# A change to a kernel

A Trainium2 kernel in raw Bass. Each change is traced through the code before it is run; then its result is given, and at the end why.

## The inputs

From the reference program:

~~~python
kernel_name = 'mk_cond_resid_d4_seqx_r4_7bdc89'
~~~

The reference program's inputs, by name, type and shape:

~~~text
x: float32 [128, 64, 1024]
itok_B_8_3872: int32 [128]
itok_B_3_7: int32 [128]
itok_B_4_50: int32 [128]
itok_B_0_31: int32 [128]
L0_cond_log_dt: float32 [64]
L0_cond_C: float32 [64, 64, 2]
L0_cond_log_A_real: float32 [64, 64]
L0_cond_A_imag: float32 [64, 64]
L0_cond_D: float32 [64]
L1_cond_A: float32 [8, 1024, 16]
L1_cond_B: float32 [8, 16, 1024]
L2_cond_A: float32 [64, 1024, 16]
L2_cond_B: float32 [64, 16, 1024]
L3_cond_weights: float32 [32, 64, 64]
L3_cond_biases: float32 [32, 1, 64]
~~~

## The kernel

This version passes the check below. Parts that the changes do not touch are left out, as marked.

~~~python
from contextlib import ExitStack
import concourse.bass as bass
from concourse import mybir
F32 = mybir.dt.float32
F16 = mybir.dt.float16
I32 = mybir.dt.int32
U8 = mybir.dt.uint8
ALU = mybir.AluOpType
ACT = mybir.ActivationFunctionType
P = 128
B = 128
H = 64
L = 1024
J = L // P
N = 64
R = 16
N1, N2, NS = 8, 64, 32
Q = B // 2
# ... lines 19 to 24 stand in the diff
MAGIC = 12582912.0
LOG2E = 1.4426950408889634
LN2_HI, LN2_LO = 0.693359375, -2.12194440e-4
TURN = 6.2831853071795865
TWO_PI = 6.283185
PI_2 = 1.5707963267948966
class Storage:
    pass
def storage(nc, ctx):
# ... lines 34 to 45 stand in the diff
    m.iwh = sb("iwh", [P, Q, P], F16)
    m.iwl = sb("iwl", [P, Q, P], F16)
    m.g_pairs = sb("g_pairs", [64, Q, 2, R], F32)
    m.own = sb("own", [P, 2, H], F32)
    m.own_g = sb("own_g", [64, 2, R], F32)
    m.mask = sb("mask", [P, L], U8)
    m.ident = sb("ident", [P, P], F32)
    m.eye2 = sb("eye2", [P, H], F32)
    m.x1h = sb("x1h", [P, U, L], F16)
    m.x1l = sb("x1l", [P, U, L], F16)
    m.bsel = sb("bsel", [P, 2, 4, 2, J, R], F16)
    m.asel = sb("asel", [P, U, L], F16)
    m.outt = sb("outt", [P, 2, L], F32)
    m.ids = sb("ids", [P, 4, B], I32)
    m.sel_ids = sb("sel_ids", [1, Q, 2, 2], I32)
    m.idx_a = sb("idx_a", [P, Q], I32)
    m.idx_g = sb("idx_g", [P, Q], I32)
    m.idx_w = sb("idx_w", [P, Q], I32)
    m.idx_now = sb("idx_now", [P, U, 2], I32)
    m.bias_t = sb("bias_t", [P, Q], F32)
    m.zh = sb("zh", [P, 64], F16)
    m.zl = sb("zl", [P, 64], F16)
    m.qt = sb("qt", [64, P], F32)
    m.mp = sb("mp", [64, 2, 2, 64], F32)
    m.qh = sb("qh", [P, 2, P], F16)
    m.ql = sb("ql", [64, 2, P], F16)
    m.wnow = sb("wnow", [P, 2, H], F32)
    m.wboth = sb("wboth", [P, 2, P], F32)
# ... lines 74 to 80 stand in the diff
    m.x_loaded = [sem(f"x_loaded{u}") for u in range(U)]
    m.toep_loaded = [sem(f"toep_loaded{u}") for u in range(U)]
    m.k_rest_stored = sem("k_rest_stored")
    m.x1_loaded = [sem(f"x1_loaded{u}") for u in range(U)]
# ... lines 85 to 87 left out
def transposed_a(m):
    return m.asel[:, 0:2, :], m.asel[:, 2:4, :].rearrange("p s (j n) -> p s j n", j=J)
def by_adapter(turned):
    return turned.rearrange("p j (a r) -> p a j r", r=R)
# ... lines 92 to 99 stand in the diff
    ps, ident = m.ps, m.ident
    V, S, PE = nc.vector, nc.scalar, nc.tensor
    with ExitStack() as ctx:
        def sb(name, shape, dt):
            return ctx.enter_context(nc.sbuf_tensor(name, shape, dt))
        def sem(name):
            return ctx.enter_context(nc.semaphore(name))
        logs = sb("logs", [H, 72], F32)
        aim = sb("aim", [H, N], F32)
        cri = sb("cri", [H, N, 2], F32)
        work = sb("work", [H, 19, 72], F32)
        pow2 = sb("pow2", [H, 72], I32)
# ... lines 112 to 118 stand in the diff
        onehot = sb("onehot", [NS, B], F32)
        idf = m.idf
        lenc = sb("lenc", [P, 1], I32)
        lenf = sb("lenf", [P, 1], F32)
        coli = sb("coli", [P, 4], I32)
        colf = m.colf
        cols = sb("cols", [P, 12], F32)
        def halves(t):
            f = t.rearrange("p a b -> p (a b)").bitcast(F32)
            return f[:, 0:H * TC], f[:, H * TC:2 * H * TC]
        turns_v, turns_u = halves(m.iwh[:])
        decay_v, decay_u = halves(m.iwl[:])
        sin_u = m.x1h[:].rearrange("p a b -> p (a b)").bitcast(F32)
        cos_u = m.x1l[:].rearrange("p a b -> p (a b)").bitcast(F32)
        rounded_v = m.bt[:, N1:N1 + 16, :, :, :].rearrange("p a s j r -> p (a s j r)").bitcast(F32)
        a1f = m.outt[:, 0, :]
# ... lines 135 to 142 stand in the diff
        def blocks(k):
            return ps[:, k:k + 2, :].rearrange("p s (j n) -> p (s j) n", n=P)
        logs_loaded, aim_loaded, c_loaded, d_loaded = (sem(n) for n in ("logs_loaded", "aim_loaded", "c_loaded", "d_loaded"))
        ids_loaded = sem("ids_loaded")
# ... lines 147 to 155 left out
        par_ready = sem("par_ready")
        products = sem("products")
# ... lines 158 to 162 left out
        uv_ready = sem("uv_ready")
        k_done = sem("k_done")
        khl_ready = sem("khl_ready")
        k_stored = sem("k_stored")
# ... lines 167 to 170 left out
        b_high, b_low, a_high, a_low = sem("b_high"), sem("b_low"), sem("a_high"), sem("a_low")
# ... lines 172 to 174 left out
        with nc.Block() as block:
            @block.sync
            def _(sp):
                sp.dma_start(logs[:, 0:64], log_A_real).then_inc(logs_loaded, 16)
                sp.dma_start(logs[:, 64:65], log_dt.rearrange("(h o) -> h o", o=1)).then_inc(logs_loaded, 16)
                sp.dma_start(aim[:], A_imag).then_inc(aim_loaded, 16)
                sp.dma_start(cri[:], C).then_inc(c_loaded, 16)
                sp.dma_start(nat_a.rearrange("p (a n) -> p a n", a=8), A1.rearrange("a (p k) r -> p a (k r)", k=J)).then_inc(a_loaded, 16)
# ... lines 183 to 189 stand in the diff
                sp.dma_start(biases[:], bias.rearrange("s o d -> s (o d)")).then_inc(bias_loaded, 16)
# ... lines 191 to 214 stand in the diff
            def _(gp):
                gp.memset(k0add[:], 0.0).then_inc(k0_cleared, 1)
                gp.memset(ident[:], 0.0).then_inc(const_made, 1)
                gp.wait_ge(const_made, 1)
                gp.affine_select(out=ident[:], in_=ident[:], compare_op=ALU.not_equal, fill=1.0, base=0,
                                 pattern=[[-1, P]], channel_multiplier=1).then_inc(const_made, 1)
                gp.iota(iota_i, pattern=[[1, L]], base=0, channel_multiplier=0).then_inc(iota_made, 1)
                gp.iota(coli[:, 0:1], pattern=[[0, 1]], base=0, channel_multiplier=1).then_inc(const_made, 1)
                gp.memset(zeros[:], 0.0).then_inc(const_made, 1)
                gp.wait_ge(a_loaded, 16)
                gp.tensor_copy(by_k.rearrange("p (k a r) -> p k a r", k=J, a=8),
                               nat_a.rearrange("p (a k r) -> p k a r", a=8, k=J)).then_inc(a_ordered, 1)
                gp.wait_ge(par_ready, 1)
                for dst, s in ((decay_v, 0), (decay_u, 1)):
                    gp.tensor_tensor(over_h(dst), par[:, 0, :].unsqueeze(2).broadcast_to([P, H, TC]),
                                     step[:, s, :].unsqueeze(1).broadcast_to([P, H, TC]), ALU.mult).then_inc(products, 1)
# ... lines 231 to 234 left out
            def _(act):
                act.wait_ge(angle_ready, 1)
                S.activation(work[:, 10, 0:64], work[:, 9, 0:64], ACT.Sin, scale=TWO_PI).then_inc(sine_ready, 1)
                S.activation(work[:, 11, 0:64], work[:, 9, 0:64], ACT.Sin, scale=TWO_PI / 2).then_inc(sine_ready, 1)
                act.wait_ge(b_turned, 1)
                S.activation(m.bt[:, 0:N1, 0, :, :], by_adapter(blocks(2)), ACT.Copy).then_inc(b_high, 1)
                act.wait_ge(a_turned, 1)
                S.activation(at[:, 0, :].rearrange("p (t k) -> p t k", k=J),
                             blocks(4).rearrange("p k t -> p t k"), ACT.Copy, scale=A_SCALE).then_inc(a_high, 1)
                act.wait_ge(products, 1)
                S.activation(decay_v, decay_v, ACT.Exp).then_inc(decays, 1)
                act.wait_ge(turns_u_ready, 1)
                S.activation(cos_u, turns_u, ACT.Abs).then_inc(abs_u_ready, 1)
                act.wait_ge(products, 2)
                S.activation(decay_u, decay_u, ACT.Exp).then_inc(decays, 1)
                S.activation(sin_u, turns_u, ACT.Sin, scale=-TWO_PI).then_inc(trig_s, 1)
                act.wait_ge(abs_u_ready, 1)
                S.activation(cos_u, cos_u, ACT.Sin, scale=-TWO_PI, bias=cols[:, 2:3]).then_inc(trig_c, 1)
                act.wait_ge(turns_v_ready, 1)
                S.activation(turns_v, turns_v, ACT.Sin, scale=-TWO_PI, bias=cols[:, 1:2]).then_inc(trig_v, 1)
                act.wait_ge(a1_back, 1)
                S.activation(a1c[:, 0, :, :], blocks(6), ACT.Copy, scale=A_SCALE).then_inc(a1_high, 1)
            @block.tensor
            def _(pe):
                pe.wait_ge(const_made, 2)
                pe.wait_ge(b_loaded, 16)
                for j in range(J):
                    last = PE.transpose(blocks(2)[:, j, :], nat_b[:, j * P:(j + 1) * P], ident[:])
                last.then_inc(b_turned, 1)
                pe.wait_ge(a_ordered, 1)
                for k in range(J):
                    last = PE.transpose(blocks(4)[:, k, :], by_k[:, k * P:(k + 1) * P], ident[:])
# ... lines 267 to 280 stand in the diff
                for j in range(J):
                    last = PE.transpose(blocks(6)[:, j, :], a1f[:, j * P:(j + 1) * P], ident[:])
# ... lines 283 to 290 stand in the diff
            def _(dve):
                steps = [0]
                def step_of(ins):
                    ins.then_inc(dve_step, 1)
                    steps[0] += 1
                def settle():
                    dve.wait_ge(dve_step, steps[0])
                def link(ins):
                    step_of(ins)
                    settle()
                def t(n, w=64):
                    return work[:, n, 0:w]
                def exp_parts(src, w):
                    k, r, e = t(0, w), t(1, w), t(2, w)
                    link(V.tensor_scalar(k, src, LOG2E, MAGIC, ALU.mult, ALU.add))
                    link(V.tensor_scalar(k, k, MAGIC, -126.0, ALU.subtract, ALU.max))
                    step_of(V.tensor_scalar(pow2[:, 0:w], k, 127.0, 8388608.0, ALU.add, ALU.mult))
                    link(V.scalar_tensor_tensor(r, k, -LN2_HI, src, ALU.mult, ALU.add))
                    step_of(V.tensor_copy(t(3, w), pow2[:, 0:w].bitcast(F32)))
                    link(V.scalar_tensor_tensor(r, k, -LN2_LO, r, ALU.mult, ALU.add))
                    link(V.tensor_scalar(e, r, 1 / 5040, None, ALU.mult))
                    for c in (1 / 720, 1 / 120, 1 / 24, 1 / 6, 1 / 2, 1.0):
                        link(V.scalar_tensor_tensor(e, e, c, r, ALU.add, ALU.mult))
# ... lines 314 to 319 left out
                step_of(V.tensor_scalar(step[:, 0, :], iota_t[:, 0:TC], -1.0, TC - 1.0, ALU.mult, ALU.add))
                dve.wait_ge(logs_loaded, 32)
                exp_parts(logs[:, 0:65], 65)
                link(V.scalar_tensor_tensor(t(4, 65), t(2, 65), 1.0, t(3, 65), ALU.add, ALU.mult))
# ... lines 324 to 332 left out
                step_of(V.tensor_scalar(t(8), t(7), MAGIC, None, ALU.subtract))
                link(V.reciprocal(t(17), t(17)))
                V.tensor_tensor(t(9), t(6), t(8), ALU.subtract).then_inc(angle_ready, 1)
                for half in (slice(0, 64), slice(64, 128)):
                    step_of(V.tensor_copy(packed[:, 0, half], t(5)))
                    step_of(V.tensor_copy(packed[:, 1, half], t(6)))
                exp_parts(t(5), 64)
                link(V.tensor_tensor(t(0), t(2), t(3), ALU.mult))
                link(V.scalar_tensor_tensor(t(1), t(3), -1.0, t(0), ALU.add, ALU.add))
                dve.wait_ge(sine_ready, 2)
                step_of(V.tensor_tensor(t(8), t(11), t(11), ALU.mult))
                link(V.tensor_scalar(t(2), t(1), 1.0, None, ALU.add))
# ... lines 345 to 348 left out
                link(V.scalar_tensor_tensor(t(12), t(8), -2.0, t(1), ALU.mult, ALU.add))
                step_of(V.tensor_tensor(t(2), t(12), nar, ALU.mult))
                link(V.tensor_tensor(t(16), t(12), aim[:], ALU.mult))
                step_of(V.tensor_tensor(t(13), t(3), t(2), ALU.subtract))
                link(V.tensor_tensor(t(14), t(15), t(16), ALU.add))
# ... lines 354 to 360 left out
                link(V.tensor_tensor(t(3), ci, t(13), ALU.mult))
                step_of(V.tensor_tensor(packed[:, 2, 0:64], t(0), t(1), ALU.subtract))
                step_of(V.scalar_tensor_tensor(packed[:, 2, 64:128], t(2), -1.0, t(3), ALU.mult, ALU.subtract))
                step_of(V.tensor_tensor(packed[:, 3, 0:64], t(2), t(3), ALU.add))
# ... lines 365 to 371 stand in the diff
                                         step[:, s, :].unsqueeze(1).broadcast_to([P, H, TC]), ALU.mult))
                product(turns_u, 1)
                link(V.tensor_scalar(cos_u, turns_u, MAGIC, None, ALU.add))
                V.scalar_tensor_tensor(turns_u, cos_u, MAGIC, turns_u, ALU.subtract, ALU.subtract).then_inc(turns_u_ready, 1)
                product(turns_v, 0)
                link(V.tensor_scalar(rounded_v, turns_v, MAGIC, None, ALU.add))
                link(V.scalar_tensor_tensor(turns_v, rounded_v, MAGIC, turns_v, ALU.subtract, ALU.subtract))
                V.scalar_tensor_tensor(turns_v[0:64, :], turns_v[0:64, :], -1.0, turns_v[0:64, :], ALU.mult, ALU.max).then_inc(turns_v_ready, 1)
                dve.wait_ge(turns_v_ready, 1)
                for half in range(2):
                    hs = slice(half * H // 2, (half + 1) * H // 2)
                    cut = slice(half * H // 2 * TC, (half + 1) * H // 2 * TC)
                    def coefficient(n):
                        return par[:, n, hs].unsqueeze(2).broadcast_to([P, H // 2, TC])
                    if half == 0:
                        dve.wait_ge(trig_s, 1)
                    step_of(V.tensor_tensor(over_h(sin_u)[:, hs, :], over_h(sin_u)[:, hs, :], coefficient(3), ALU.mult))
                    if half == 0:
                        dve.wait_ge(trig_c, 1)
                    link(V.tensor_tensor(over_h(cos_u)[:, hs, :], over_h(cos_u)[:, hs, :], coefficient(2), ALU.mult))
# ... lines 392 to 398 stand in the diff
                turned = blocks(4).rearrange("p k t -> p t k")
                V.tensor_copy(a1f.rearrange("p (t k) -> p t k", k=J), turned).then_inc(a1_copied, 1)
# ... lines 401 to 413 stand in the diff
                V.tensor_tensor(khl[:, 1, :], kf, khl[:, 0, :], ALU.subtract).then_inc(khl_ready, 1)
                dve.wait_ge(a1_high, 1)
                V.scalar_tensor_tensor(a1c[:, 1, :, :], blocks(6), A_SCALE, a1c[:, 0, :, :], ALU.mult, ALU.subtract).then_inc(a1_low, 1)
# ... lines 417 to 419 left out
                step_of(V.tensor_scalar(coli[:, 1:2], coli[:, 0:1], 4, 1, ALU.logical_shift_right, ALU.bitwise_and))
                step_of(V.tensor_scalar(coli[:, 2:3], coli[:, 0:1], 15, None, ALU.bitwise_and))
                link(V.tensor_scalar(coli[:, 3:4], coli[:, 0:1], 6, None, ALU.logical_shift_right))
                step_of(V.tensor_scalar(m.mask[:], iota_t, lenf[:, 0:1], None, ALU.is_lt))
# ... lines 424 to 430 stand in the diff
    ps, ident = m.ps, m.ident
    V, S, PE, GP = nc.vector, nc.scalar, nc.tensor, nc.gpsimd
    TURNS = H // U
    with ExitStack() as ctx:
        def sem(name):
            return ctx.enter_context(nc.semaphore(name))
        tmp = ctx.enter_context(nc.sbuf_tensor("tmp", [P, 2, Q], F32))
        cols = ctx.enter_context(nc.sbuf_tensor("row_cols", [P, 10], F32))
        row_step, rows_ready = sem("row_step"), sem("rows_ready")
        x1_stored = [sem(f"x1_stored{u}") for u in range(U)]
# ... lines 441 to 447 stand in the diff
        held_gather = sem("held_gather")
        w_gathered = [sem(f"w_gathered{u}") for u in range(2)]
        g_gathered = [sem(f"g_gathered{u}") for u in range(2)]
# ... lines 451 to 457 left out
        b_high, b_low, a_high, a_low = sem("b_high"), sem("b_low"), sem("a_high"), sem("a_low")
        a_stored, g_done, g_out_ready, g_stored = sem("a_stored"), sem("g_done"), sem("g_out_ready"), sem("g_stored")
        nat_b = natural_b(m)
        nat_a = m.outt[:, 0, :]
# ... lines 462 to 472 stand in the diff
                body(i, group=True, next_group=True)
            body(G - 1, group=True)
            with eng.Fori(G, TURNS - 1) as i:
                body(i)
            body(TURNS - 1, last=True)
        with nc.Block() as block:
            @block.sync
            def _(sp):
                def load_x(h, u):
                    sp.dma_start(m.xt[:, u, :], x[:, bass.ds(h, 1), :].rearrange("b o t -> b (o t)")).then_inc(m.x_loaded[u], 16)
# ... lines 483 to 488 stand in the diff
                            v = (u + 3) % U
                            if not (first and u == 0):
                                sp.wait_ge(x1_stored[v], 16 * (i + (1 if u else 0)))
                            load_x(h + 3, v)
                            load_toeplitz(m, sp, h + 3, v)
                        if next_group and u == 2:
                            if group:
                                sp.wait_ge(b_turned, i)
# ... lines 497 to 503 stand in the diff
                        sp.dma_start(rows[:, bass.ds((i - 1) * 8, 8), :], g_out.rearrange("p (a r) -> p a r", r=R)).then_inc(g_stored, 16)
                        sp.dma_start(group_rows(m)[bass.ds(i * P, P), :, :], at).then_inc(a_stored, 16)
                def load_group(g):
                    sp.dma_start(nat_b, B2.rearrange("a r t -> (a r) t")[bass.ds((g - 1) * P, P), :]).then_inc(b_loaded, 16)
                    sp.dma_start(nat_a.rearrange("p (a n) -> p a n", a=8),
                                 A2.rearrange("a (p k) r -> p a (k r)", k=J)[:, bass.ds((g - 1) * 8, 8), :]).then_inc(a_loaded, 16)
# ... lines 510 to 516 left out
            def _(gp):
                w_src = W.rearrange("s c d -> (s c) d")
                def gather_w(q, v):
                    GP.tensor_copy(m.idx_now[:, v, 0:1], m.idx_w[:, bass.ds(q, 1)]).then_inc(idx_copied, 1)
                    gp.wait_ge(idx_copied, q + 1)
                    gp.sem_inc(held_gather, 1)
                    gp.indirect_dma_start(m.wnow[:, v, :], None, w_src,
                                          bass.IndirectOffsetOnAxis(ap=m.idx_now[:, v, 0:1], axis=0)).then_inc(w_gathered[v], 16)
                def keep_w(i, first=False, last=False):
                    for u in range(U):
# ... lines 527 to 532 left out
                        GP.tensor_tensor(m.wnow[:, v, :], m.wnow[:, v, :], m.eye2[:], ALU.add).then_inc(w_plus, 1)
                        gp.wait_ge(w_plus, q + 1)
                        both = m.wboth[:, v, :]
# ... lines 536 to 538 left out
                        high = m.iwh[:, bass.ds(q, 1), :].rearrange("p o d -> p (o d)")
                        GP.tensor_copy(high, both).then_inc(w_high, 1)
                        gp.wait_ge(w_high, q + 1)
                        GP.tensor_tensor(m.iwl[:, bass.ds(q, 1), :].rearrange("p o d -> p (o d)"), both, high,
                                         ALU.subtract).then_inc(w_low, 1)
                def gather_g(q, v):
                    GP.tensor_copy(m.idx_now[:, v, 1:2], m.idx_g[:, bass.ds(q, 1)]).then_inc(idx_copied, 1)
                    gp.wait_ge(idx_copied, Q + q + 1)
                    gp.sem_inc(held_gather, 1)
                    gp.indirect_dma_start(m.gnow[:, v, :], None, m.g_rows,
                                          bass.IndirectOffsetOnAxis(ap=m.idx_now[0:64, v, 1:2], axis=0)).then_inc(g_gathered[v], 16)
                def keep_g(i, first=False, last=False):
                    for u in range(U):
# ... lines 552 to 557 left out
                        GP.tensor_tensor(m.g_pairs[:, bass.ds(q, 1), :, :].rearrange("p o b r -> p (o b) r"),
                                         m.gnow[:, v:v + 1, :].broadcast_to([64, 2, R]), m.own_g[:], ALU.mult).then_inc(g_kept, 1)
# ... lines 560 to 569 left out
                gp.wait_ge(w_low, Q)
                gp.wait_ge(g_kept, Q)
            @block.scalar
            def _(act):
                def body(i, first=False, last=False, group=False, next_group=False):
                    for u in range(U):
                        h = i * U + u
# ... lines 577 to 582 stand in the diff
                            S.activation(by_k.rearrange("p (k a r) -> p k a r", k=J, a=8),
                                         nat_a.rearrange("p (a k r) -> p k a r", a=8, k=J), ACT.Copy).then_inc(a_ordered, 1)
                        if group and u == 1:
                            act.wait_ge(b_turned, i)
                            S.activation(m.bt[:, bass.ds(i * 8, 8), 0, :, :], by_adapter(group_turned), ACT.Copy).then_inc(b_high, 1)
                        if group and u == 2:
                            act.wait_ge(a_turned, i)
                            act.wait_ge(a_stored, 16 * i - 16)
                            S.activation(at[:, 0, :].rearrange("p (t k) -> p t k", k=J),
                                         group_turned.rearrange("p k t -> p t k"), ACT.Copy, scale=A_SCALE).then_inc(a_high, 1)
                        if group and u == 3:
                            act.wait_ge(g_done, i)
                            act.wait_ge(g_stored, 16 * i - 16)
                            S.activation(g_out, group_g, ACT.Copy, scale=1 / A_SCALE).then_inc(g_out_ready, 1)
                turns(act, body)
            @block.vector
            def _(dve):
                def selection_rows():
                    steps = [0]
                    def step_of(ins):
                        ins.then_inc(row_step, 1)
                        steps[0] += 1
                    def settle():
                        dve.wait_ge(row_step, steps[0])
                    def link(ins):
                        step_of(ins)
                        settle()
# ... lines 610 to 612 left out
                    step_of(V.tensor_scalar(col(3), lf, -1.0, 1.0, ALU.mult, ALU.add))
                    step_of(V.tensor_scalar(col(5), lf, float(R), None, ALU.mult))
                    step_of(V.scalar_tensor_tensor(col(9), sf, -64.0, pf, ALU.mult, ALU.add))
                    link(V.scalar_tensor_tensor(col(6), sf, float((N1 + N2) * R), rf, ALU.mult, ALU.add))
                    step_of(V.tensor_scalar(col(4), col(3), float(R), None, ALU.mult))
                    step_of(V.scalar_tensor_tensor(col(6), lf, float(N1 * R), col(6), ALU.mult, ALU.add))
                    step_of(V.tensor_scalar(col(7), col(3), float(R * N2), None, ALU.mult))
                    link(V.scalar_tensor_tensor(col(8), col(3), float(N2), lf, ALU.mult, ALU.add))
                    link(V.tensor_tensor(col(8), col(8), rf, ALU.mult))
                    link(V.scalar_tensor_tensor(col(8), lf, float(GROW), col(8), ALU.mult, ALU.add))
                    pair = m.idf[:].rearrange("p n (q b) -> p n b q", b=2)
                    for k in range(4):
                        rows, b = slice(32 * k, 32 * k + 32), k % 2
                        step_of(V.tensor_scalar(tmp[rows, 0, :], pair[rows, 1, b, :], col(4, rows), col(6, rows), ALU.mult, ALU.add))
                        step_of(V.tensor_scalar(tmp[rows, 1, :], pair[rows, 1, b, :], col(7, rows), col(8, rows), ALU.mult, ALU.add))
                    settle()
                    for k in range(4):
                        rows, b = slice(32 * k, 32 * k + 32), k % 2
                        step_of(V.scalar_tensor_tensor(m.idx_a[rows, :], pair[rows, 2, b, :], col(5, rows), tmp[rows, 0, :], ALU.mult, ALU.add))
                        step_of(V.scalar_tensor_tensor(m.idx_g[rows, :], pair[rows, 2, b, :], col(3, rows), tmp[rows, 1, :], ALU.mult, ALU.add))
# ... lines 633 to 635 left out
                    for b in range(2):
                        rows = slice(64 * b, 64 * b + 64)
                        step_of(V.tensor_scalar(m.idx_w[rows, :], pair[rows, 3, b, :], float(H), col(9, rows), ALU.mult, ALU.add))
                        step_of(V.tensor_copy(m.eye2[rows, :], ident[rows, 64 * b:64 * b + 64]))
                        step_of(V.memset(m.own[rows, b, :], 1.0))
                        step_of(V.memset(m.own_g[32 * b:32 * b + 32, b, :], 1.0))
                    for layer in range(2):
                        step_of(V.tensor_copy(m.sel_ids[:, :, :, layer], m.ids[0:1, 1 + layer, :].rearrange("o (q b) -> o q b", b=2)))
                    settle()
                    dve.sem_inc(rows_ready, 1)
# ... lines 646 to 659 stand in the diff
                            V.tensor_tensor(m.bt[:, cut, 1, :, :], by_adapter(group_turned), m.bt[:, cut, 0, :, :], ALU.subtract).then_inc(b_low, 1)
                        if group and u == 1:
                            dve.wait_ge(a_high, i)
                            V.scalar_tensor_tensor(at[:, 1, :].rearrange("p (t k) -> p t k", k=J), group_turned.rearrange("p k t -> p t k"), A_SCALE,
                                                   at[:, 0, :].rearrange("p (t k) -> p t k", k=J), ALU.mult, ALU.subtract).then_inc(a_low, 1)
                low_part(0, 0)
                selection_rows()
                turns(dve, body)
            @block.tensor
            def _(pe):
                def turn(i, u, early):
# ... lines 671 to 694 stand in the diff
                    pe.wait_ge(g_out_ready, g - 1)
                    for j in range(J):
                        last = PE.transpose(group_turned[:, j, :], nat_b[:, j * P:(j + 1) * P], ident[:])
                    last.then_inc(b_turned, 1)
                def turn_a(g):
                    pe.wait_ge(a_ordered, g)
                    pe.wait_ge(b_low, g)
                    for k in range(J):
                        last = PE.transpose(group_turned[:, k, :], by_k[:, k * P:(k + 1) * P], ident[:])
                    last.then_inc(a_turned, 1)
                def join(g):
                    pe.wait_ge(a_low, g)
                    for j in range(J):
                        for k, (a, b) in enumerate(((0, 0), (0, 1), (1, 0))):
                            last = PE.matmul(group_g, a1c[:, a, j, :], m.bt[:, bass.ds(g * 8, 8), b, j, :],
                                             start=(j == 0 and k == 0), stop=(j == J - 1 and k == 2))
# ... lines 711 to 720 left out
def pair_stage(nc, m, out):
    ps, ident = m.ps, m.ident
    V, S, PE, GP = nc.vector, nc.scalar, nc.tensor, nc.gpsimd
    TURNS = Q // U
    with ExitStack() as ctx:
        def sem(name):
            return ctx.enter_context(nc.semaphore(name))
# ... lines 728 to 749 left out
        with nc.Block() as block:
            @block.sync
            def _(sp):
                def store(p, u):
                    sp.wait_ge(out_ready, p + 1)
                    sp.dma_start(out_dst[bass.ds(p * P, P), :], m.outt[:, u % 2, :]).then_inc(out_stored[u % 2], 16)
# ... lines 756 to 767 left out
                for u in range(2):
                    sp.wait_ge(out_stored[u], 16 * (Q // 2))
            @block.gpsimd
            def _(gp):
# ... lines 772 to 774 left out
                for slot in range(2):
                    for copy in range(2):
                        for b in range(2):
                            GP.tensor_copy(m.mp[32 * b:32 * b + 32, slot, copy, 32 * b:32 * b + R],
                                           ident[32 * b:32 * b + 32, 32 * b:32 * b + R]).then_inc(cleared, 1)
                gp.wait_ge(cleared, 10)
                def body(i, first, last):
                    for u in range(U):
# ... lines 783 to 785 left out
                        GP.tensor_copy(m.idx_now[:, u, 0:1], m.idx_a[:, bass.ds(p, 1)]).then_inc(a_idx, 1)
                        gp.wait_ge(a_idx, p + 1)
                        gp.sem_inc(held_gather, 1)
                        gp.indirect_dma_start(m.asel[:, u, :], None, m.a_rows,
                                              bass.IndirectOffsetOnAxis(ap=m.idx_now[:, u, 0:1], axis=0)).then_inc(a_gathered[u], 16)
                        if not (first and u < 2):
                            gp.wait_ge(mq_done, p - 1)
                        for copy in range(2):
                            GP.tensor_copy(m.mp[:, u % 2, copy, :].rearrange("p (b l r) -> p b l r", b=2, l=2)[:, :, 1, :],
                                           m.g_pairs[:, bass.ds(p, 1), :, :].rearrange("p o b r -> p (o b) r")).then_inc(m_selected, 1)
                turns(gp, body)
            @block.scalar
            def _(act):
                def high_turned(p, u):
# ... lines 800 to 802 left out
                    S.activation(m.xTh[:, u % 2, :, :], psT, ACT.Copy).then_inc(x1Th_ready, 1)
                def high(p, u, count):
                    act.wait_ge(m.x1_loaded[u % U], count)
                    S.activation(m.x1h[:, u % U, :], m.xt[:, u % U, :], ACT.Copy).then_inc(x1h_ready, 1)
                def body(i, first, last):
                    for u in range(U):
                        p = i * U + u
                        if not (first and u < 2):
# ... lines 811 to 813 left out
                            S.activation(m.outt[:, u % 2, :], ps[:, 2 + 2 * (u % 2):4 + 2 * (u % 2), :].rearrange("p s n -> p (s n)"),
                                         ACT.Identity, bias=m.bias_t[:, bass.ds(p - 2, 1)]).then_inc(out_ready, 1)
# ... lines 816 to 820 left out
                def high_q(p, u):
                    act.wait_ge(mq_done, p + 1)
                    S.activation(m.qh[:, u % 2, :], psM, ACT.Copy).then_inc(qh_ready, 1)
# ... lines 824 to 827 left out
                for u in range(2):
                    act.wait_ge(o_done, Q - 1 + u)
                    act.wait_ge(out_stored[u], 16 * (Q // 2 - 1))
                    S.activation(m.outt[:, u, :], ps[:, 2 + 2 * u:4 + 2 * u, :].rearrange("p s n -> p (s n)"),
                                 ACT.Identity, bias=m.bias_t[:, Q - 2 + u:Q - 1 + u]).then_inc(out_ready, 1)
            @block.vector
            def _(dve):
                def low_turned(p, u):
                    dve.wait_ge(x1Th_ready, p + 1)
                    V.tensor_tensor(m.xTl[:, u % 2, :, :], psT, m.xTh[:, u % 2, :, :], ALU.subtract).then_inc(x1Tl_ready, 1)
# ... lines 838 to 843 left out
                def select(ids, u):
                    for n in range(4):
                        table = m.bt[:, N1:, :, :, :] if n % 2 else m.bt[:, 0:N2, :, :, :]
                        V.tensor_copy(m.bsel[:, u % 2, n, :, :, :].rearrange("p s j r -> p (s j r)"),
                                      table[:, bass.ds(ids[n], 1), :, :, :].rearrange("p o s j r -> p (o s j r)")).then_inc(b_selected, 1)
                def body(i, first, last):
                    for u in range(U):
# ... lines 851 to 854 left out
                        V.scalar_tensor_tensor(m.zl[:], psZ, 1 / A_SCALE, m.zh[:], ALU.mult, ALU.subtract).then_inc(zl_ready, 1)
# ... lines 856 to 862 left out
                        for b in range(2):
                            rows, part = slice(32 * b, 32 * b + 32), slice(64 * b, 64 * b + 64)
                            V.tensor_copy(m.qt[rows, part], psQ[rows, part]).then_inc(qt_ready, 1)
                        dve.wait_ge(x1h_ready, p + 1)
                        V.tensor_tensor(m.x1l[:, u, :], m.xt[:, u, :], m.x1h[:, u, :], ALU.subtract).then_inc(x1l_ready, 1)
                        dve.wait_ge(qh_ready, p + 1)
                        V.tensor_tensor(m.ql[:, u % 2, :], psM[0:64, :], m.qh[0:64, u % 2, :], ALU.subtract).then_inc(ql_ready, 1)
# ... lines 870 to 876 left out
            def _(pe):
# ... lines 878 to 882 left out
                def mix(p, u, bank, early):
# ... lines 884 to 888 left out
                    cut = slice(bank * 512, bank * 512 + 512)
                    for k, (w, xp) in enumerate(((m.iwh, m.x1h), (m.iwh, m.x1l), (m.iwl, m.x1h))):
                        PE.matmul(o, w[:, bass.ds(p, 1), :].rearrange("p o d -> p (o d)"), xp[:, u, cut], start=(k == 0), stop=False)
                def turn_q(p, u):
                    pe.wait_ge(qt_ready, 2 * p + 2)
                    pe.wait_ge(m_selected, 2 * p + 2)
                    PE.matmul(psM, m.mp[:, u % 2, :, :].rearrange("p c n -> p (c n)"), m.qt[:], start=True, stop=True).then_inc(mq_done, 1)
                def add_adapters(p, u, count):
                    pe.wait_ge(ql_ready, p + 1)
                    pe.wait_ge(a_gathered[u], count)
                    for bank in range(2):
                        o = ps[:, 2 + 2 * (u % 2) + bank, :]
                        cut = slice(bank * 512, bank * 512 + 512)
# ... lines 902 to 960 left out
~~~

## The check

Each version is built for the chip and then run in the instruction-level simulator with its race detector on. The run must end, and the outputs must be finite and agree with the reference within bounds. A version can fail by a data race, a semaphore race, a deadlock, NaN or inf, wrong values, a read of memory that it has not written, or a refusal by the build. The simulator fills memory that was never written with NaN and refuses most reads of bytes that still belong to an earlier tile.

## Change 1, to the kernel above

~~~diff
--- before.py
+++ after.py
@@ -19,6 +19,10 @@
 G = 1 + N2 * R // P
 TC = 32
 KPAD = L + P
+HALF, QUARTER = L // 2, L // 4
+KROW = KPAD + 2 * HALF
+TW, DW = L - QUARTER, QUARTER + P
+CH = H // 2
 A_SCALE = 64.0
 GROW = N1 * R * N2
 U = 4
@@ -34,12 +38,17 @@
     m = Storage()
     def sb(name, shape, dt):
         return ctx.enter_context(nc.sbuf_tensor(name, shape, dt))
-    m.k_rows = nc.dram_tensor("k_rows", (H, 2, KPAD), F16).ap()
+    m.k_rows = nc.dram_tensor("k_rows", (H, 2, KROW), F16).ap()
     m.x1_rows = nc.dram_tensor("x1_rows", (B, H, L), F32).ap()
     m.a_rows = nc.dram_tensor("a_rows", (2 * (N1 + N2) * R, L), F16).ap()
     m.g_rows = nc.dram_tensor("g_rows", (GROW + R, R), F32).ap()
     m.xt = sb("xt", [P, U, L], F32)
-    m.toep = sb("toep", [P, U, 2, L], F16)
+    m.toep = sb("toep", [P, U, 2, TW], F16)
+    m.diff = sb("diff", [P, U, 2, 2, DW], F16)
+    m.common = sb("common", [P, QUARTER], F32)
+    m.xS = sb("xS", [P, 2, 2, P], F32)
+    m.xSh = sb("xSh", [P, 2, 2, P], F16)
+    m.xSl = sb("xSl", [P, 2, 2, P], F16)
     m.xTh = sb("xTh", [P, 2, J, P], F16)
     m.xTl = sb("xTl", [P, 2, J, P], F16)
     m.bt = sb("bt", [P, N1 + N2, 2, J, R], F16)
@@ -74,7 +83,7 @@
     m.gnow = sb("gnow", [64, 2, R], F32)
     m.idf = sb("idf", [P, 4, B], F32)
     m.colf = sb("colf", [P, 4], F32)
-    m.khl = sb("khl", [P, 2, 512], F16)
+    m.khl = sb("khl", [P, 2, CH * TC], F16)
     m.ps = ctx.enter_context(nc.psum_tensor("ps", [P, 8, 512], F32))
     def sem(name):
         return ctx.enter_context(nc.semaphore(name))
@@ -92,8 +101,11 @@
 def group_rows(m):
     return m.a_rows.rearrange("(s n) t -> n s t", s=2)
 def load_toeplitz(m, sp, h, u):
-    row = bass.AP(m.k_rows.tensor, h * (2 * KPAD), [[1, P], [KPAD, 2], [1, L]])
-    sp.dma_start(m.toep[:, u, :, :], row).then_inc(m.toep_loaded[u], 16)
+    row = h * (2 * KROW)
+    sp.dma_start(m.toep[:, u, :, :], bass.AP(m.k_rows.tensor, row + QUARTER, [[1, P], [KROW, 2], [1, TW]])).then_inc(m.toep_loaded[u], 16)
+    for n in range(2):
+        sp.dma_start(m.diff[:, u, :, n, :],
+                     bass.AP(m.k_rows.tensor, row + (KPAD + n * HALF), [[1, P], [KROW, 2], [1, DW]])).then_inc(m.toep_loaded[u], 16)
 def load_x1(m, sp, p, u):
     sp.dma_start(m.xt[:, u, :], m.x1_rows.rearrange("b c t -> (b c) t")[bass.ds(p * P, P), :]).then_inc(m.x1_loaded[u], 16)
 def setup_stage(nc, m, x, lens, id1, id2, id3, log_dt, C, log_A_real, A_imag, D, A1, B1, bias):
@@ -112,7 +124,7 @@
         packed = sb("packed", [H, 4, P], F32)
         par = sb("par", [P, 4, H], F32)
         step = sb("step", [P, 2, TC], F32)
-        k0add = sb("k0add", [P, 16], F32)
+        k0add = sb("k0add", [P, CH], F32)
         khl = m.khl
         zeros = sb("zeros", [P, P], F16)
         biases = sb("biases", [NS, H], F32)
@@ -135,8 +147,9 @@
         iota_t = m.outt[:, 1, :]
         iota_i = m.bsel[:].rearrange("p a b c d e -> p (a b c d e)").bitcast(I32)
         nat_b = natural_b(m)
-        nat_a, by_k, kf = (m.toep[:, n, :, :].rearrange("p a b -> p (a b)").bitcast(F32) for n in range(3))
-        kf = kf[:, 0:512]
+        spare = m.toep[:].rearrange("p u a b -> p (u a b)").bitcast(F32)
+        nat_a, by_k, kf = (spare[:, n * 1024:(n + 1) * 1024] for n in range(3))
+        u_all = m.bt[:, N1 + 16:N1 + 48, :, :, :].rearrange("p a s j r -> p (a s j r)").bitcast(F32).rearrange("p (h n) -> p h n", h=H)
         at, a1c = transposed_a(m)
         def over_h(t):
             return t.rearrange("p (h c) -> p h c", c=TC)
@@ -183,7 +196,7 @@
                 sp.wait_ge(iota_made, 2)
                 sp.dma_start(nat_b, B1.rearrange("a r t -> (a r) t")).then_inc(b_loaded, 16)
                 sp.wait_ge(k0_cleared, 1)
-                sp.dma_start(k0add[TC - 1:P:TC, :], D.rearrange("(q j) -> q j", j=16)).then_inc(d_loaded, 16)
+                sp.dma_start(k0add[TC - 1:P:2 * TC, :], D.rearrange("(q j) -> q j", j=CH)).then_inc(d_loaded, 16)
                 sp.dma_start(lenc[:], lens.rearrange("(b o) -> b o", o=1)).then_inc(ids_loaded, 16)
                 for n, v in enumerate((lens, id1, id2, id3)):
                     sp.dma_start(m.ids[:, n, :], v.rearrange("(o b) -> o b", o=1).broadcast_to([P, B])).then_inc(ids_loaded, 16)
@@ -191,24 +204,23 @@
                 for h in range(3):
                     sp.dma_start(m.xt[:, h, :], x[:, h, :]).then_inc(m.x_loaded[h], 16)
                 sp.wait_ge(const_made, 4)
-                sp.dma_start(m.k_rows[:, :, L:].rearrange("h s z -> (h s) z"), zeros[:]).then_inc(k_stored, 16)
+                sp.dma_start(m.k_rows[:, :, L:KPAD].rearrange("h s z -> (h s) z"), zeros[:]).then_inc(k_stored, 16)
                 sp.dma_start(m.g_rows[GROW:GROW + R, :], ident[0:R, 0:R]).then_inc(g_stored, 16)
                 sp.wait_ge(a_low, 1)
                 sp.dma_start(group_rows(m)[0:P, :, :], at).then_inc(a_stored, 16)
                 def store_k(q, signal):
-                    for part in range(2):
-                        sp.dma_start(
-                            m.k_rows[16 * q:16 * q + 16, part, 0:L].rearrange("h (a c) -> a h c", c=TC),
-                            khl[32 * q:32 * q + 32, part, :].rearrange("a (h c) -> a h c", c=TC)).then_inc(signal, 16)
+                    for n, start in enumerate((0, KPAD)):
+                        for part in range(2):
+                            sp.dma_start(
+                                m.k_rows[CH * q:CH * (q + 1), part, start:start + L].rearrange("h (a c) -> a h c", c=TC),
+                                khl[64 * q + 32 * n:64 * q + 32 * n + 32, part, :].rearrange("a (h c) -> a h c", c=TC)).then_inc(signal, 16)
                 sp.wait_ge(khl_ready, 1)
                 store_k(0, k_stored)
                 store_k(1, m.k_rest_stored)
-                sp.wait_ge(k_stored, 48)
+                sp.wait_ge(k_stored, 80)
                 sp.wait_ge(a_turned, 1)
                 for h in range(3):
                     load_toeplitz(m, sp, h, h)
-                for q in (2, 3):
-                    store_k(q, m.k_rest_stored)
                 sp.wait_ge(g_stored, 16)
                 sp.wait_ge(a_stored, 16)
             @block.gpsimd
@@ -267,14 +279,14 @@
                 last.then_inc(a_turned, 1)
                 pe.wait_ge(packed_ready, 1)
                 for n in range(4):
-                    last = PE.transpose(ps[:, 1, n * H:(n + 1) * H], packed[:, n, :], ident[0:H, 0:H])
+                    last = PE.transpose(ps[:, 7, n * H:(n + 1) * H], packed[:, n, :], ident[0:H, 0:H])
                 last.then_inc(packed_turned, 1)
                 pe.wait_ge(v_ready, 1)
                 for h in range(H):
-                    q, j = h // 16, h % 16
-                    if j == 0 and q % 2 == 0:
-                        pe.wait_ge(uv_ready, q // 2 + 1)
-                    last = PE.matmul(ps[32 * q:32 * q + 32, 0, j * TC:(j + 1) * TC], over_h(cos_u)[:, h, :],
+                    q, j = h // CH, h % CH
+                    if j == 0:
+                        pe.wait_ge(uv_ready, q + 1)
+                    last = PE.matmul(ps[64 * q:64 * q + 64, j // 16, j % 16 * TC:(j % 16 + 1) * TC], u_all[:, h, :],
                                      over_h(turns_v)[:, h, :], start=True, stop=True)
                 last.then_inc(k_done, 1)
                 pe.wait_ge(a1_copied, 1)
@@ -283,8 +295,9 @@
                 last.then_inc(a1_back, 1)
                 pe.wait_ge(bias_loaded, 16)
                 pe.wait_ge(onehot_ready, 1)
+                pe.wait_ge(b_low, 1)
                 for b in range(2):
-                    last = PE.matmul(ps[64 * b:64 * b + 64, 1, 256:256 + Q], biases[:],
+                    last = PE.matmul(ps[64 * b:64 * b + 64, 2, 0:Q], biases[:],
                                      onehot[:].rearrange("s (q b) -> s b q", b=2)[:, b, :], start=True, stop=True)
                 last.then_inc(bias_done, 1)
             @block.vector
@@ -365,7 +378,7 @@
                 link(V.tensor_tensor(packed[:, 3, 64:128], t(0), t(1), ALU.subtract))
                 dve.sem_inc(packed_ready, 1)
                 dve.wait_ge(packed_turned, 1)
-                V.tensor_copy(par[:], ps[:, 1, 0:4 * H].rearrange("p (n h) -> p n h", n=4)).then_inc(par_ready, 1)
+                V.tensor_copy(par[:], ps[:, 7, 0:4 * H].rearrange("p (n h) -> p n h", n=4)).then_inc(par_ready, 1)
                 dve.wait_ge(par_ready, 1)
                 def product(dst, s):
                     link(V.tensor_tensor(over_h(dst), par[:, 1, :].unsqueeze(2).broadcast_to([P, H, TC]),
@@ -392,7 +405,10 @@
                     link(V.tensor_tensor(cos_u[:, cut], cos_u[:, cut], sin_u[:, cut], ALU.subtract))
                     if half == 0:
                         dve.wait_ge(decays, 2)
-                    V.tensor_tensor(cos_u[:, cut], cos_u[:, cut], decay_u[:, cut], ALU.mult).then_inc(uv_ready, 1)
+                    link(V.tensor_tensor(u_all[:, hs, 0:TC], over_h(cos_u)[:, hs, :], over_h(decay_u)[:, hs, :], ALU.mult))
+                    step_of(V.tensor_tensor(u_all[:, hs, 32:48], u_all[:, hs, 0:16], u_all[:, hs, 8:24], ALU.subtract))
+                    link(V.tensor_tensor(u_all[:, hs, 48:64], u_all[:, hs, 16:32], u_all[:, hs, 8:24], ALU.subtract))
+                    dve.sem_inc(uv_ready, 1)
                 dve.wait_ge(b_high, 1)
                 V.tensor_tensor(m.bt[:, 0:N1, 1, :, :], by_adapter(blocks(2)), m.bt[:, 0:N1, 0, :, :], ALU.subtract).then_inc(b_low, 1)
                 dve.wait_ge(a_high, 1)
@@ -401,13 +417,13 @@
                 V.scalar_tensor_tensor(at[:, 1, :].rearrange("p (t k) -> p t k", k=J), turned, A_SCALE,
                                        at[:, 0, :].rearrange("p (t k) -> p t k", k=J), ALU.mult, ALU.subtract).then_inc(a_low, 1)
                 dve.wait_ge(const_made, 3)
-                link(V.tensor_scalar(coli[:, 1:2], coli[:, 0:1], TC - 1, None, ALU.bitwise_and))
+                link(V.tensor_scalar(coli[:, 1:2], coli[:, 0:1], 2 * TC - 1, None, ALU.bitwise_and))
                 link(V.tensor_copy(cols[:, 10:11], coli[:, 1:2]))
                 link(V.tensor_scalar(cols[:, 10:11], cols[:, 10:11], TC - 1.0, None, ALU.is_equal))
                 dve.wait_ge(d_loaded, 16)
                 link(V.tensor_scalar(k0add[:], k0add[:], cols[:, 10:11], None, ALU.add))
                 dve.wait_ge(k_done, 1)
-                link(V.tensor_copy(kf, ps[:, 0, :]))
+                link(V.tensor_copy(kf, ps[:, 0:2, :].rearrange("p s n -> p (s n)")))
                 k0 = over_h(kf)[:, :, TC - 1]
                 link(V.tensor_tensor(k0, k0, k0add[:], ALU.add))
                 link(V.tensor_copy(khl[:, 0, :], kf))
@@ -424,7 +440,7 @@
                 link(V.tensor_copy(colf[:], coli[:]))
                 V.tensor_scalar(onehot[:], idf[0:NS, 3, :], colf[0:NS, 0:1], None, ALU.is_equal).then_inc(onehot_ready, 1)
                 dve.wait_ge(bias_done, 1)
-                link(V.tensor_copy(m.bias_t[:], ps[:, 1, 256:256 + Q]))
+                link(V.tensor_copy(m.bias_t[:], ps[:, 2, 0:Q]))
                 dve.wait_ge(a1_low, 1)
                 dve.wait_ge(b_low, 1)
 def channel_stage(nc, m, x, W, A2, B2):
@@ -441,7 +457,11 @@
         xT_done = sem("xT_done")
         xTh_ready = sem("xTh_ready")
         xTl_ready = sem("xTl_ready")
+        second_copied, xS_step, xS_ready = sem("second_copied"), sem("xS_step"), sem("xS_ready")
+        low_done = sem("low_done")
         conv_done = sem("conv_done")
+        common_added = sem("common_added")
+        low_ready = sem("low_ready")
         x1_ready = sem("x1_ready")
         idx_copied = sem("idx_copied")
         held = sem("held")
@@ -462,11 +482,13 @@
         by_k = m.outt[:, 1, :]
         at, a1c = transposed_a(m)
         g_out = m.x1h[:, 0, 0:2 * P].bitcast(F32)
+        conv_low = ps[:, 4, :]
+        def conv_high(h2):
+            return ps[:, 5 + h2, :]
+        conv_common = ps[:, 7, 0:QUARTER]
         turned = ps[:, 0:2, :].rearrange("p s (j n) -> p (s j) n", n=P)
         group_turned = ps[:, 2:4, :].rearrange("p s (j n) -> p (s j) n", n=P)
         group_g = ps[:, 2, 0:P]
-        def conv_out(h2):
-            return ps[:, 4 + 2 * h2:6 + 2 * h2, :]
         def turns(eng, body):
             body(0, first=True, next_group=True)
             with eng.Fori(1, G - 1) as i:
@@ -483,6 +505,7 @@
                 def body(i, first=False, last=False, group=False, next_group=False):
                     for u in range(U):
                         h = i * U + u
+                        sp.wait_ge(low_ready, h + 1)
                         sp.wait_ge(x1_ready, h + 1)
                         sp.dma_start(m.x1_rows[:, bass.ds(h, 1), :].rearrange("b o t -> b (o t)"), m.xt[:, u, :]).then_inc(x1_stored[u], 16)
                         if not (last and u):
@@ -497,7 +520,7 @@
                                 sp.wait_ge(a_turned, i)
                             load_group(i + 1)
                     if first:
-                        sp.wait_ge(m.k_rest_stored, 96)
+                        sp.wait_ge(m.k_rest_stored, 64)
                     if group:
                         sp.wait_ge(g_out_ready, i)
                         rows = m.g_rows[0:GROW, :].rearrange("(n a) r -> n a r", n=P)
@@ -577,6 +600,7 @@
                         act.wait_ge(xT_done, h + 1)
                         if not (first and u < 2):
                             act.wait_ge(conv_done, h - 1)
+                        S.activation(m.xS[:, u % 2, :, :], turned[:, 2:4, :], ACT.Copy).then_inc(second_copied, 1)
                         S.activation(m.xTh[:, u % 2, :, :], turned, ACT.Copy).then_inc(xTh_ready, 1)
                         if group and u == 0:
                             act.wait_ge(a_loaded, 16 * i)
@@ -646,14 +670,30 @@
                 def low_part(h, u):
                     dve.wait_ge(xTh_ready, h + 1)
                     V.tensor_tensor(m.xTl[:, u % 2, :, :], turned, m.xTh[:, u % 2, :, :], ALU.subtract).then_inc(xTl_ready, 1)
+                    both, high = m.xS[:, u % 2, :, :], m.xSh[:, u % 2, :, :]
+                    dve.wait_ge(second_copied, h + 1)
+                    V.tensor_tensor(both, turned[:, 0:2, :], both, ALU.add).then_inc(xS_step, 1)
+                    dve.wait_ge(xS_step, 2 * h + 1)
+                    V.tensor_copy(high, both).then_inc(xS_step, 1)
+                    dve.wait_ge(xS_step, 2 * h + 2)
+                    V.tensor_tensor(m.xSl[:, u % 2, :, :], both, high, ALU.subtract).then_inc(xS_ready, 1)
                 def body(i, first=False, last=False, group=False, next_group=False):
                     for u in range(U):
                         h = i * U + u
                         if not (last and u == 3):
                             low_part(h + 1, u + 1)
+                        dve.wait_ge(low_done, h + 1)
+                        dve.sem_inc(held, 1)
+                        V.copy_predicated(m.xt[:, u, 0:HALF], m.mask[:, 0:HALF], conv_low[:, ::-1]).then_inc(low_ready, 1)
                         dve.wait_ge(conv_done, h + 1)
+                        V.tensor_copy(m.common[:], conv_common).then_inc(common_added, 1)
+                        dve.wait_ge(common_added, 2 * h + 1)
+                        high = conv_high(u % 2)
+                        V.tensor_tensor(high.rearrange("p (q n) -> p q n", q=2), high.rearrange("p (q n) -> p q n", q=2),
+                                        m.common[:].unsqueeze(1).broadcast_to([P, 2, QUARTER]), ALU.add).then_inc(common_added, 1)
+                        dve.wait_ge(common_added, 2 * h + 2)
                         dve.sem_inc(held, 1)
-                        V.copy_predicated(m.xt[:, u, :], m.mask[:], conv_out(u % 2).rearrange("p s n -> p (s n)")[:, ::-1]).then_inc(x1_ready, 1)
+                        V.copy_predicated(m.xt[:, u, HALF:L], m.mask[:, HALF:L], high[:, ::-1]).then_inc(x1_ready, 1)
                         if group and u == 0:
                             dve.wait_ge(b_high, i)
                             cut = bass.ds(i * 8, 8)
@@ -671,24 +711,44 @@
                     h = i * U + u
                     pe.wait_ge(m.x_loaded[u % U], 16 * (i + 1 + u // U))
                     if not (early and u == 0):
-                        pe.wait_ge(xTl_ready, h)
+                        pe.wait_ge(xS_ready, h)
                     for j in range(J):
                         last = PE.transpose(turned[:, j, :], m.xt[:, u % U, j * P:(j + 1) * P], ident[:])
                     last.then_inc(xT_done, 1)
                 def convolve(i, u, early):
                     h = i * U + u
-                    out = conv_out(u % 2)
+                    toep, diff = m.toep[:, u, :, :], m.diff[:, u, :, :, :]
+                    def products(out, xs, rhs, start, stop):
+                        for k, (x_part, part) in enumerate(((0, 0), (0, 1), (1, 0))):
+                            last = PE.matmul(out, xs[x_part], rhs(part), start=start and k == 0, stop=stop and k == 2)
+                        return last
+                    def blocks_of(parts, j):
+                        return [t[:, u % 2, j, :] for t in parts]
+                    x_parts, s_parts = (m.xTh, m.xTl), (m.xSh, m.xSl)
                     pe.wait_ge(xTl_ready, h + 1)
-                    pe.wait_ge(m.toep_loaded[u], 16 * (i + 1))
+                    pe.wait_ge(m.toep_loaded[u], 48 * (i + 1))
+                    if not (early and u == 0):
+                        pe.wait_ge(low_ready, h)
+                    for j in range(4):
+                        last = products(conv_low[:, 0:HALF - j * P], blocks_of(x_parts, j),
+                                        lambda part: toep[:, part, HALF - QUARTER + j * P:TW], j == 0, j == 3)
+                    last.then_inc(low_done, 1)
                     if not early:
                         pe.wait_ge(x1_ready, h - 1)
-                    for j in range(J):
-                        for k, (xT, part) in enumerate(((m.xTh, 0), (m.xTh, 1), (m.xTl, 0))):
-                            for bank in range(2 if j < 4 else 1):
-                                y0, y1 = bank * 512, min(bank * 512 + 512, L - j * P)
-                                last = PE.matmul(out[:, bank, 0:y1 - y0], xT[:, u % 2, j, :],
-                                                 m.toep[:, u, part, y0 + j * P:y1 + j * P],
-                                                 start=(j == 0 and k == 0), stop=(j == 7 - 4 * bank and k == 2))
+                    high = conv_high(u % 2)
+                    for j in range(4, J):
+                        products(high[:, 0:L - j * P], blocks_of(x_parts, j),
+                                 lambda part: toep[:, part, j * P - QUARTER:TW], j == 4, False)
+                    for n in range(2):
+                        for j in range(2):
+                            products(high[:, n * QUARTER:(n + 1) * QUARTER], blocks_of(x_parts, 2 * n + j),
+                                     lambda part: diff[:, part, n, j * P:j * P + QUARTER], False, n == 1 and j == 1)
+                    pe.wait_ge(xS_ready, h + 1)
+                    if not (early and u == 0):
+                        pe.wait_ge(common_added, 2 * h - 1)
+                    for j in range(2):
+                        last = products(conv_common, blocks_of(s_parts, j),
+                                        lambda part: toep[:, part, j * P:j * P + QUARTER], j == 0, j == 1)
                     last.then_inc(conv_done, 1)
                 def turn_b(g):
                     pe.wait_ge(b_loaded, 16 * g)
~~~

### Trace

1. The hunks in order.
   - Constants: HALF=512, QUARTER=256, KROW=1152+1024=2176, TW=768, DW=384, CH=32.
   - Storage: `k_rows` widens, `toep` narrows, `diff`, `common`, `xS`, `xSh`, `xSl` are new, `khl` doubles.
   - `load_toeplitz`: three DMAs on `toep_loaded[u]`.
   - Setup: `k0add` is 32 wide, `spare` and `u_all` are views, D goes to partitions 31 and 95, `store_k` has four DMAs, and the counts become 80 and 64.
   - Setup PSUM: packed transposes move to bank 7, K matmuls use banks 0 and 1, bias uses bank 2 with a `b_low` wait.
   - Channel stage: new semaphores; conv banks 4, 5/6 and 7; SP waits `low_ready`; ACT writes `xS`; DVE builds sums and adds the common part; PE has new products.

2. Space. The storage tensors sum to about 186160 bytes per partition (toep 12288, diff 12288, bt 36864, xt 16384, iwh+iwl 32768, khl 4096 and the rest). The printed setup tensors add about 11400, giving about 197600. The skill's SBUF page gives about 208 KiB usable, so more than 14 KiB remains.

3. Views. `spare` holds 4·2·768 fp16 = 12288 bytes = 3072 fp32, exactly three slices of 1024. `u_all` covers bt rows 24 to 56: 32·512 = 16384 bytes = 64·64 fp32. `rounded_v` ends at row 24 and the printed B writes use rows 0 to 8. The body of `natural_b` is left out; its load waits for `iota_made`, and nothing printed puts it in bt.

4. Row contents. The unchanged scheme has row[z] = k[1023−z], with z = 32a+c. Columns 32:48 of `u_all` are u[0:16]−u[8:24], giving row[z]−row[z+256] for z<512. Columns 48:64 give row[z+512]−row[z+256]. The K matmul puts these on partitions 64q+32 to 64q+63. `store_k` with n=1 writes them from KPAD, so the two tables start at KPAD and KPAD+512. The end is KPAD+1024 = KROW, in bounds.

5. Do the D and identity additions leak into difference rows? `coli & 63 == 31` selects partitions 31 and 95, matching `TC - 1:P:2 * TC`. Both are K rows with a=31, so z=1023. The difference table at z'=511 omits that change, yet `diff` reads at most p+w = 127+383 = 510. It does not matter.

6. Setup readiness. Half 0 writes h 0..31, links the product, then both differences; `link` waits on all counted steps before `dve.sem_inc(uv_ready, 1)`. PE waits q+1 at h=0 and h=32. Outputs for h=0, 16, 31, 32 go to (partition 0, bank 0, col 0), (0, bank 1, 0), (0, bank 1, 480), (64, bank 0, 0). M is 64 and the output region [64, 32] fits.

7. PSUM moves. Bank 7 is read into `par` before `par_ready`, and the U/V chain that feeds PE depends on it, so later `blocks(6)` writes follow. Bank 2 held `blocks(2)`; ACT reads it before `b_high`, DVE before `b_low`, and PE now has `pe.wait_ge(b_low, 1)`. DVE reaches `b_low` before anything that needs bias, so no cycle forms.

8. DMA counts. zeros 16 + 4·16 = 80; the second `store_k` gives 64. Both waits are full totals. Loads for h=0..2 overwrite `nat_a`, `by_k` and part of `kf` (slot 2 is bytes 6144 to 9216, kf starts at 8192). `a_turned` closes the first two and `khl_ready` closes kf. During body 0, rows up to h=6 are loaded, all below 32, and the rest wait for 64. `khl` persists, so unfinished stores stay safe.

9. Toeplitz bounds. `toep` w is row[256+p+w], maximum 1150 < 1152, with zeros from 1024. Low: y=512+y', so w=256+128j+y', lengths 512, 384, 256, 128. High j=4: w 256:768, 512 columns; j=7: 640:768, 128 columns. Differences: w = 128j to 128j+256 ≤ 384. Common: w up to 384.

10. Algebra. For j<4, Y0 = A0x0+A1x1 = A1(x0+x1)+(A0−A1)x0; Y1 = A1(x0+x1)+(A2−A1)x1. The difference products use blocks 2n+j at quarter n, and `xS` is blocks {0,1}+{2,3}. Signs match step 4. Reversed low covers t 0..511, reversed high covers 512..1023.

11. Accumulation. The start of `high` is j=4 over all 512 columns, and later products go to subsets with start False. Low and common begin with their full widths, each in its own bank. No second start lands in an open bank.

12. PE against DVE over banks. At h=0 the waits are skipped. At h=1, low waits `low_ready` 1 and common waits `common_added` 1, the copy at h=0. At h=2, `high` bank 5 waits `x1_ready` 1. At h=63: 63, 62 and 125. DVE values at h are 2h+1 then 2h+2, each waited before the next use. The call lines with `early` are left out; the existing `x1_ready` use fits h<2.

13. `xS` reuse. ACT at h waits `conv_done` h−1, and convolve(h−2) had waited `xS_ready` h−1, so DVE has finished with that slot. `xSh` and `xSl` rewrites follow `second_copied`, which follows the same wait. ACT and DVE reads of `turned` are separated by both `xTh_ready` and `second_copied`.

14. PE `turn` now waits `xS_ready` h instead of `xTl_ready` h. Is the xTl read of `turned` finished? It is issued earlier on VectorE than the op raising `xS_ready`, with two waited ops between. The skill's VectorE page says the next op does not start until the pipe empties, though a non-held one may start earlier; its PSUM page calls the queue strict FIFO. Each `xS_step` wait is on an op issued after xTl, so completion order holds unless a later op overtakes an earlier one.

15. Deadlock at a middle h. DVE low_part(h+1) needs turn(h+1) and ACT's `conv_done` h; convolve(h−1) needs DVE body h−2 and low_part(h−1). Convolve(h) needs body h−1. The chain descends. This assumes turn(h+1) precedes convolve(h), in left-out lines unchanged by the diff.

16. Loads and stores. SP waits both ready counts before storing xt. Slot (u+3)%4 belonged to h−1, whose convolution is over. `48 * (i + 1)` equals three DMAs per load. `held` now rises twice per h; the printed code has no wait on it, and any wait would be in left-out lines.

17. Operands. Each new DVE two-input op has at most one PSUM tensor, PSUM writes are fp32, and Pool gets no PSUM operand. The same-engine RAW on `both`, `high` and `common` all have waits.

18. Weighing. No fault is found. The riskiest access is the next transpose into `turned` against the xTl read, closed by `pe.wait_ge(xS_ready, h)` through VectorE order. The forecast is a pass, with small doubt over that order and the unseen lines.

Verdict before the run: it passes the check (chance of passing: 85 in 100).

### Result

The version passed the check.

## Why change 1 passed

A near version failed with a data race:

~~~text
PsumBankConflict: PSUM bank conflict (core 0): DVE READ(ps) and the earlier Activation READ(ps) both use PSUM bank 0, partitions 0-31, and nothing orders them: the earlier instruction is Activation instruction #13 and engine DVE is only synchronized with Activation instructions through #12.
Prior Instruction I-1315 : ACT Activation out=[dt.float32@xS_set:[[512, 128], [1, 256]]] in=[dt.float32@ps_set+256:[[4096, 128], [1, 256]], 0, 1, 0] func=ActivationFunctionType.Copy  update:S[second_copied]++1
[cut]
~~~

From that version to this one:

~~~diff
--- before.py
+++ after.py
@@ -486,6 +486,5 @@
         def conv_high(h2):
             return ps[:, 5 + h2, :]
-        def conv_common(h2):
-            return ps[:, 7, h2 * QUARTER:(h2 + 1) * QUARTER]
+        conv_common = ps[:, 7, 0:QUARTER]
         turned = ps[:, 0:2, :].rearrange("p s (j n) -> p (s j) n", n=P)
         group_turned = ps[:, 2:4, :].rearrange("p s (j n) -> p (s j) n", n=P)
@@ -602,6 +601,6 @@
                         if not (first and u < 2):
                             act.wait_ge(conv_done, h - 1)
+                        S.activation(m.xS[:, u % 2, :, :], turned[:, 2:4, :], ACT.Copy).then_inc(second_copied, 1)
                         S.activation(m.xTh[:, u % 2, :, :], turned, ACT.Copy).then_inc(xTh_ready, 1)
-                        S.activation(m.xS[:, u % 2, :, :], turned[:, 2:4, :], ACT.Copy).then_inc(second_copied, 1)
                         if group and u == 0:
                             act.wait_ge(a_loaded, 16 * i)
@@ -688,5 +687,5 @@
                         V.copy_predicated(m.xt[:, u, 0:HALF], m.mask[:, 0:HALF], conv_low[:, ::-1]).then_inc(low_ready, 1)
                         dve.wait_ge(conv_done, h + 1)
-                        V.tensor_copy(m.common[:], conv_common(u % 2)).then_inc(common_added, 1)
+                        V.tensor_copy(m.common[:], conv_common).then_inc(common_added, 1)
                         dve.wait_ge(common_added, 2 * h + 1)
                         high = conv_high(u % 2)
@@ -746,6 +745,8 @@
                                      lambda part: diff[:, part, n, j * P:j * P + QUARTER], False, n == 1 and j == 1)
                     pe.wait_ge(xS_ready, h + 1)
+                    if not (early and u == 0):
+                        pe.wait_ge(common_added, 2 * h - 1)
                     for j in range(2):
-                        last = products(conv_common(u % 2), blocks_of(s_parts, j),
+                        last = products(conv_common, blocks_of(s_parts, j),
                                         lambda part: toep[:, part, j * P:j * P + QUARTER], j == 0, j == 1)
                     last.then_inc(conv_done, 1)
~~~

The easiest place to break was the new ScalarE read of `turned`. `S.activation(m.xS[:, u % 2, :, :], turned[:, 2:4, :], ACT.Copy)` reads the upper half of PSUM bank 0. VectorE's first read, the `m.xTl` subtraction, covers banks 0 and 1 and waits only for `dve.wait_ge(xTh_ready, h + 1)`. The wait on `second_copied` comes after it, so it cannot protect that read.

What protects it is ACT order. The `m.xS` copy is issued before the `m.xTh` copy that raises `xTh_ready`. The PSUM skill page calls ScalarE's queue strict FIFO, so the count h + 1 also covers the `m.xS` copy.

The near version had these two copies swapped. Its message names the ACT read at `ps_set+256` that updates `second_copied`, as instruction #13, with DVE synchronized only through #12. That #12 is likely the `m.xTh` copy, and the unnamed DVE read is likely the `m.xTl` subtraction.

The rule comes from the message, and the PSUM skill page agrees: two engines on one bank and quadrant collide, read against read included. The page measured this on trn2; the near version on a chip is not run.

The trace in hindsight. The forecast was right. No step weighed the deciding order, ACT's `m.xS` copy before its `m.xTh` copy; step 13 came nearest and closed it with a false reason.

Step 13 is false in "separated by both `xTh_ready` and `second_copied`". VectorE's first read of `turned` follows only the wait on `xTh_ready`; `second_copied` is waited for after that subtraction is issued. Only the later sum has both waits.

The other numbers recount: 186160 bytes of storage, about 11400 for setup, 80 and 64 for the stores, 1150 and 510 for the reads, 125 for `common_added` at h=63.

The pass settles, for the checker, step 14's doubt over `xS_ready` covering the `m.xTl` read. Steps 3, 12, 15 and 16 leaned on left-out lines.

To carry over. When a second ScalarE read of a PSUM bank and quadrant is added ahead of a VectorE read there, check that a wait placed before VectorE's first read covers the last ScalarE instruction reading that bank, for example on a semaphore raised by that instruction or by a later ScalarE compute instruction, as a wait placed after that read does not guard it.
